# A change to a kernel

A Trainium2 kernel in Tile for eight cores. Each change is traced through the code before it is run; then its result is given, and at the end why.

## The inputs

From the reference program:

~~~python
kernel_name = 'mk_sandwich_d2_jaxref_r8_a08c00'
~~~

The reference program's inputs, by name, type and shape, before any split over the cores:

~~~text
L0_attn_x: bfloat16 [8, 512, 128]
L0_attn_qkv_w: bfloat16 [384, 128]
L0_attn_qkv_b: bfloat16 [384]
L0_attn_out_w: bfloat16 [128, 128]
L0_attn_out_b: bfloat16 [128]
L0_ffn_base_w: bfloat16 [128, 128]
L0_ffn_base_b: bfloat16 [128]
L0_ffn_lora_A: bfloat16 [128, 8]
L0_ffn_lora_B: bfloat16 [8, 8, 128]
L0_ffn_router_w: bfloat16 [8, 128]
L0_ffn_router_b: bfloat16 [8]
L1_attn_time_decay: bfloat16 [128]
L1_attn_time_mix_k: bfloat16 [1, 1, 128]
L1_attn_time_mix_v: bfloat16 [1, 1, 128]
L1_attn_time_mix_r: bfloat16 [1, 1, 128]
L1_attn_Wk: bfloat16 [128, 128]
L1_attn_Wv: bfloat16 [128, 128]
L1_attn_Wr: bfloat16 [128, 128]
L1_attn_Wo: bfloat16 [128, 128]
L1_attn_ln_g: bfloat16 [128]
L1_attn_ln_b: bfloat16 [128]
L1_ffn_W_gate: bfloat16 [128, 8]
L1_ffn_W1: bfloat16 [8, 128, 512]
L1_ffn_b1: bfloat16 [8, 512]
L1_ffn_W2: bfloat16 [8, 512, 128]
L1_ffn_b2: bfloat16 [8, 128]
~~~

## The kernel

This version passes the check below. Parts that the changes do not touch are left out, as marked.

~~~python
import random
from contextlib import ExitStack, contextmanager
import numpy as np
import ml_dtypes
import concourse.tile as tile
from concourse import mybir
F32 = mybir.dt.float32
F16 = mybir.dt.float16
BF16 = mybir.dt.bfloat16
ALU = mybir.AluOpType
ACTF = mybir.ActivationFunctionType
AX = mybir.AxisListType
CORES = ("core_a", "core_b", "hbm")
P = 128
S = 512
NT = 4
H = 16
DH = 8
E = 8
SEED, NOISE = 659798, 0
PRICE = (0.3, 2)
BUSY = 200
EPS = 1e-5
SC = 16.0
BIAS = {'att': (8000, 0, 0, 0), 'chain': (2000, 15000, 153000, 109000), 'exp': (4000, 1000, 4000, -6000)}
def input_shard_spec():
    return {"L0_attn_x": (CORES, None, None)}
def _consts():
    h16 = np.float16
    i = np.arange(P)
    slopes = 0.5 ** np.arange(H)
    ident = np.eye(P)
    center = np.eye(P) - 1.0 / P
    corr = -2.0 * np.maximum(i[:, None] - i[None, :], 0) / SC
    base = np.concatenate([ident, -ident, center, corr], axis=1).astype(h16)
    mdiag = np.exp(-np.abs(i[:, None] - i[None, :])[None] * slopes[:, None, None])
    mdiag = mdiag.reshape(4, 4, P, P).transpose(0, 2, 1, 3).astype(ml_dtypes.bfloat16)
    pos = np.arange(S) / SC
    slope_row = np.zeros((2, 4, 4, 32))
    const_row = np.zeros((2, 4, 4, 32))
    for g in range(4):
        for a in range(4):
            s = slopes[4 * g + a] * SC
            for b, f in ((9, 1.0), (11, -2.0)):
                slope_row[0, g, a, b] = 1
                const_row[0, g, a, b + 1] = 1
                const_row[1, g, a, b] = -s * f
                slope_row[1, g, a, b + 1] = s * f
            const_row[1, g, a, 8] = 1
    sel = np.zeros((P, E, P))
    for e in range(E):
        sel[e, e, P - 1] = 1
        sel[E + e, e, :P - 1] = 1
    return dict(base=base, mdiag=mdiag, pos=pos.reshape(1, S).astype(h16), slope=slope_row.reshape(1, 1024).astype(h16),
                const=const_row.reshape(1, 1024).astype(h16), sel=sel.reshape(P, E * P).astype(h16))
LAT = {
    ("PE", "DVE"): 200, ("PE", "ACT"): 200, ("PE", "POOL"): 200, ("PE", "PE"): 0,
    ("DVE", "PE"): 180, ("DVE", "ACT"): 130, ("DVE", "POOL"): 155, ("DVE", "DVE"): 75, ("DVE", "SP"): 150,
    ("ACT", "PE"): 180, ("ACT", "DVE"): 110, ("ACT", "POOL"): 130, ("ACT", "ACT"): 120,
    ("POOL", "PE"): 180, ("POOL", "DVE"): 90, ("POOL", "ACT"): 130, ("POOL", "POOL"): 60, ("POOL", "SP"): 150,
}
PSUM_NAMES = set()
def _width(ap):
    n = 1
    for d in ap.shape[1:]:
        n *= d
    return n
def _region(ap):
    size = mybir.dt.size(ap.dtype)
    lo = hi = 0
    pat = ap.ap
    row = pat[0][0]
    off = ap.offset % row if row else ap.offset
    for st, n in pat[1:]:
        if st >= 0:
            hi += st * (n - 1)
        else:
            lo += st * (n - 1)
    lo, hi = (off + lo) * size, (off + hi + 1) * size
    if "PSUM" in str(ap.space).upper():
        lo, hi = 0, 4096
        PSUM_NAMES.add(ap.name)
    return ap.name, lo, hi
class Unit:
    __slots__ = ("eng", "calls", "reads", "writes", "dur", "mode", "cols", "weight", "extra", "alt", "link", "follow", "name", "preds", "succs", "level", "start", "end", "tag", "idx")
class Engine:
    def __init__(self, rec, name, real):
        self.rec, self.name, self.real = rec, name, real
    def __getattr__(self, method):
        def call(*a, **k):
            self.rec.add(self, method, a, k)
        return call
class Recorder:
    def __init__(self, nc):
        self.nc = nc
        self.units = []
        self.open = None
        self.tag = None
        self.tensor = Engine(self, "PE", nc.tensor)
        self.vector = Engine(self, "DVE", nc.vector)
        self.scalar = Engine(self, "ACT", nc.scalar)
        self.gpsimd = Engine(self, "POOL", nc.gpsimd)
        self.sync = Engine(self, "SP", nc.sync)
    def new(self, eng):
        u = Unit()
        u.eng, u.calls, u.reads, u.writes, u.dur, u.mode = eng, [], [], [], 0.0, None
        u.cols, u.weight, u.extra, u.alt = [], 0.0, 0.0, None
        u.tag, u.idx, u.name, u.link, u.follow = self.tag, len(self.units), None, None, {}
        u.start = -1
        self.units.append(u)
        return u
    @contextmanager
    def block(self, eng):
        self.open = self.new(eng)
        yield
        self.open = None
    def either(self, link=None, **ways):
        first = None
        for name, way in ways.items():
            u = self.new(name)
            self.open = u
            if way is not None:
                method, a, k = way
                self.add({"DVE": self.vector, "ACT": self.scalar, "POOL": self.gpsimd}[name], method, a, k)
            self.open = None
            if first is None:
                first, u.alt, u.link = u, {}, link
            else:
                self.units.pop()
                first.reads += u.reads
                first.writes += u.writes
            first.alt[name] = (u.calls, u.dur)
            if link is not None and u.calls:
                link.follow[name] = u.dur + 120
        return first
    def relu(self, out, in_):
        self.either(DVE=("tensor_scalar", (out, in_, 0.0, None, ALU.max), {}), ACT=("activation", (out, in_, ACTF.Relu), {}))
    def evac(self, out, in_):
        self.either(DVE=("tensor_copy", (out, in_), {}), ACT=("copy", (out, in_), {}))
    def vp(self, method, *a):
        self.either(DVE=(method, a, {}), POOL=(method, a, {}))
    def custom(self, eng, fn, reads, writes, dur):
        u = self.new(eng)
        u.name = "send"
        u.calls.append(fn)
        u.reads, u.writes, u.dur = [_region(r) for r in reads], [_region(w) for w in writes], dur
    def add(self, eng, method, a, k):
        u = self.open or self.new(eng.name)
        assert u.eng == eng.name
        real = getattr(eng.real, method)
        u.calls.append(lambda: real(*a, **k))
        isap = lambda v: hasattr(v, "ap") and hasattr(v, "offset")
        aps = [v for v in a if isap(v)] + [v for n, v in k.items() if isap(v) and n not in ("out", "accum_out")]
        if "out" in k:
            outs = [k["out"]]
# ... lines 156 to 160 left out
        u.writes += [_region(v) for v in outs]
        if method == "matmul" and k.get("start") is False:
            u.reads.append(_region(outs[0]))
        u.dur += self.cost(u, eng.name, method, outs, aps, dict(k, rest=a))
    def cost(self, u, eng, method, outs, ins, k):
        out = outs[0]
        n = _width(out)
        if method == "dma_start":
# ... lines 169 to 175 left out
                    break
                run *= n
            u.weight = max(10.0, size / (340.0 if run * mybir.dt.size(out.dtype) >= 512 else 180.0))
            return 60.0 if eng == "SP" else 120.0
        if eng == "PE":
            rows = ins[0].shape[0]
            mode = "small" if rows <= 32 else "full"
            extra = 0.0
            if u.mode is None:
                u.mode = [mode, mode]
            elif u.mode[1] != mode:
                extra, u.mode[1] = 108.0, mode
            share = 2 if "tile_position" in k else 1
            u.cols.append(n / share)
            u.weight += n * rows / 128
            u.extra += extra
            return max(27.0, n / 1.2 / share) + extra
        if method == "memset":
            return 60 + n * 1.0
        psum = lambda v: "PSUM" in str(v.space).upper()
        if eng == "ACT":
            if method == "preload_act_table_set":
                return 1300.0
            ptr = sum(hasattr(k.get(x), "ap") for x in ("bias", "scale"))
            return (51 if psum(ins[0]) else 93) + 0.833 * n + 93 * ptr + (93 if "accum_out" in k else 0)
        m = max([n] + [_width(v) for v in ins])
        half = all(mybir.dt.size(v.dtype) == 2 for v in [out] + ins if _width(v) == n)
        ptrs = sum(1 for v in ins[1:] if _width(v) == 1)
        if eng == "POOL":
            if method == "tensor_tensor":
                return 505.0 if k.get("op") == ALU.pow or ALU.pow in k.get("rest", ()) else 145 + 1.85 * n
            return 150 + 0.84 * n + (82 if ptrs < 2 else 318) * ptrs / max(ptrs, 1)
        if method == "bn_stats":
# ... lines 209 to 217 left out
        if method == "tensor_tensor":
            ptrs = 0
        per = 0.52 if half and method != "scalar_tensor_tensor" else 1.04
        if half and method == "tensor_scalar" and not psum(ins[0]):
            per = 0.26
        return 66 + per * n + 62 * ptrs
    def schedule(self):
        units = self.units
        hist = {}
        for u in units:
            u.preds, u.succs = {}, []
            def dep(v):
                if v is not u and v.idx not in u.preds:
                    u.preds[v.idx] = v
                    v.succs.append(u)
            for nm, lo, hi in u.reads:
                for (l, h, v, w) in hist.get(nm, ()):
                    if w and l < hi and lo < h:
                        dep(v)
            for nm, lo, hi in u.writes:
                for (l, h, v, w) in hist.get(nm, ()):
                    if l < hi and lo < h:
                        dep(v)
            for nm, lo, hi in u.reads:
                for (l, h, v, w) in hist.get(nm, ()):
                    if nm in PSUM_NAMES and v.eng != u.eng and l < hi and lo < h:
                        dep(v)
            for nm, lo, hi in u.writes:
                lst = hist.setdefault(nm, [])
                lst[:] = [e for e in lst if not (lo <= e[0] and e[1] <= hi)]
            for nm, lo, hi in u.reads:
                hist.setdefault(nm, []).append((lo, hi, u, False))
            for nm, lo, hi in u.writes:
                hist[nm].append((lo, hi, u, True))
        engines = lambda u: (u.eng,) if not u.alt else (u.link.eng,) if u.link and u.link.start >= 0 else tuple(u.alt)
        lat = lambda e, f: LAT.get((e, f), 150)
        delay = lambda u, v: 0 if u.tag == "load" else min(lat(e, f) for e in engines(u) for f in engines(v))
        for u in reversed(units):
            u.level = u.dur + max([delay(u, v) + v.level for v in u.succs], default=0.0)
        noise = random.Random(SEED)
        for u in units:
            if isinstance(u.tag, tuple):
                u.level += BIAS[u.tag[0]][u.tag[1]]
            elif u.tag == "half":
                u.level += 201000.0
            elif u.tag == "qk":
                u.level += BIAS["att"][0]
            else:
                u.level += 200000.0
            u.level += noise.random() * NOISE
        hw = q = 0.0
        arrive = {}
        done = []
        for u in units:
            if u.tag == "load":
# ... lines 273 to 275 left out
                arrive[u.idx] = q + 900
        free = dict.fromkeys(("PE", "DVE", "ACT", "POOL", "SP"), 0.0)
        mode = "full"
        tick, phase, counts = 8192 / 2.4, 1873.0, {}
# ... lines 280 to 282 left out
        def push(u):
            for e in engines(u):
                t = 0.0
                for v in u.preds.values():
                    t = max(t, v.end + (0 if u.alt and not u.alt.get(e, (0, 1))[1] else 0 if v.tag == "load" else 8000 if v.name == "send" and e == "PE" else lat(v.eng, e)))
                est[u.idx, e] = t
                ready[e].append(u)
        def length(u, e):
            return u.alt[e][1] if u.alt else u.dur
        for u in units:
            if not npred[u.idx]:
                push(u)
        order = []
        exps = sum(1 for u in units if u.eng == "ACT" and u.tag and u.tag[0] == "att")
        while len(order) < len(units):
            best = None
            for e, lst in ready.items():
                if lst:
                    t0 = max(free[e], min(est[u.idx, e] for u in lst))
                    if best is None or t0 < best[0]:
                        best = (t0, e)
            t0, e = best
# ... lines 305 to 346 left out
def kernel(tc, ins, outs):
# ... lines 348 to 351 left out
    with ExitStack() as es:
# ... lines 353 to 355 left out
        def ct(shape, dt, name):
            return cp.tile(shape, dt, name=name)
        def wt(gi, shape, dt, name, bufs=2):
            serial[0] += 1
            return ct(shape, dt, "%s_g%d_%d" % (name, gi, serial[0]))
        sp_banks = [psum.tile([P, 2, 512], F32, name="sp%d" % n) for n in range(2)]
        sm_banks = [psum.tile([P, 512], F32, name="sm%d" % n) for n in range(3)]
        po_bank = psum.tile([P, 512], F32, name="po")
        turn = [0]
        def view(bank, shape, dt=F32):
            n = 1
            for d in shape[1:]:
                n *= d
            ap = bank[0:shape[0], 0:n * mybir.dt.size(dt) // 4]
            if dt != F32:
                ap = ap.bitcast(dt)
            if len(shape) == 3:
                ap = ap.rearrange("p (a b) -> p a b", b=shape[2])
            return ap
        def sp_tile():
            turn[0] += 1
            return sp_banks[turn[0] % 2][:]
        def sm_tile(gi, shape, dt=F32):
            return view((sm_banks + [po_bank])[gi % 4], shape, dt)
        def po_tile(shape):
            return view(po_bank, shape)
# ... lines 382 to 386 left out
        cc = es.enter_context(tc.collective(replica_groups=[list(range(8))], sems=NT + 2,
                                            shared_outs=[e[:] for e in every + again] + [fl_every[:]]))
# ... lines 389 to 446 left out
        b2r = ct([P, P], BF16, "b2r")
        real.gpsimd.memset(b2r[:], 0.0)
        nc.sync.dma_start(out=b2r[0:E, :], in_=ins["L1_ffn_b2"][:, :])
        w2 = ct([P, E, 4, P], BF16, "w2")
# ... lines 451 to 455 left out
        nc.vector.memset(ones[:], 1.0)
        nhalf = ct([P, 8], F32, "nhalf")
        nc.gpsimd.memset(nhalf[:], -0.5)
        reps = ct([P, 1], F32, "reps")
        nc.gpsimd.memset(reps[:], float(np.sqrt(EPS / P)))
        NST = 36
        stt = ct([P, NST, 9], F32, "stt")
        nc.gpsimd.memset(stt[:, :, 6:9], 0.0)
        nc.gpsimd.memset(stt[:, :, 8:9], EPS * P)
        st_i = [0]
        vA = ct([P, NT, H, 9], F16, "vA")
        nc.gpsimd.memset(vA[:, :, :, 8:9], 1.0)
        xcT = ct([P, S + 1], F16, "xcT")
        nc.gpsimd.memset(xcT[:, 0:1], 0.0)
        gsA = ct([P, NT, P], F16, "gsA")
        nc.gpsimd.memset(gsA[:], 0.0)
        rowc = ct([P, P], F16, "rowc")
        nc.gpsimd.memset(rowc[:], 0.0)
        xmT = ct([P, NT, P], F16, "xmT")
        nc.gpsimd.memset(xmT[:], 1.0)
        tdf = ct([P, P], F32, "tdf")
        nc.gpsimd.memset(tdf[:], 1.0)
        pw = po_tile([P, S])
        def keep_warm(n):
            for _ in range(n):
                nc.tensor.matmul(pw[:, 0:256], warm[:, 0:P], warm[:, 0:256], start=True, stop=True)
        keep_warm(14)
        mv0 = ct([P, NT, 2], F32, "mv0")
        rs0 = ct([P, NT], F32, "rs0")
        for hf in (slice(0, 2), slice(2, 4)):
            nc.tag = "half" if hf.start == 0 else "start"
            for t in range(hf.start, hf.stop):
                nc.vector.bn_stats(stt[:, t, 0:6], x_sb[:, t, :])
            for t in range(hf.start, hf.stop):
                nc.vector.bn_aggr(mv0[:, t, :], stt[:, t, :])
            nc.scalar.activation(rs0[:, hf], mv0[:, hf, 1], ACTF.Ln)
            nc.scalar.activation(rs0[:, hf], rs0[:, hf], ACTF.Exp, scale=-0.5)
        st_i[0] = NT
        nbias = ct([P, NT], F32, "nbias")
        nc.gpsimd.tensor_scalar(nbias[:], mv0[:, :, 0], -float(P) ** -0.5, float(np.sqrt(EPS / P)), ALU.mult, ALU.add)
        wv = ct([P, P], F16, "wv")
        pt = sm_tile(0, [P, 384])
        pts = pt[:].rearrange("p (a t) -> p t a", t=3)
        for t in range(3):
            nc.tensor.matmul(pts[:, t, :], qkvw[:, t * P:(t + 1) * P], ident, start=True, stop=False)
            nc.tensor.matmul(pts[:, t, :], qkvw[:, t * P + 127:t * P + 128].to_broadcast([P, P]), nident, start=False, stop=True)
        keep_warm(3)
        ptv = pt[:].rearrange("p (h c) -> p h c", c=24)
        isq = 1.0 / float(np.sqrt(8.0))
        nc.scalar.mul(wqk[0:127, 0, :, 0:DH], ptv[0:127, :, 0:8], isq)
        nc.scalar.copy(wqk[0:127, 1, :, 0:DH], ptv[0:127, :, 8:16])
        nc.scalar.copy(wv[:].rearrange("p (h c) -> p h c", c=8), ptv[:, :, 16:24])
        xn0 = ct([P, NT, P], F16, "xn0")
        for hf in range(2):
            nc.tag = "half" if hf == 0 else "start"
            tp0 = sm_tile(1, [P, 256], F16) if hf == 0 else sp_banks[0][:, 0, 0:128].bitcast(F16)
            for t in range(2 * hf, 2 * hf + 2):
                nc.vector.tensor_scalar(xn0[:, t, :], x_sb[:, t, :], mv0[:, t, 0:1], rs0[:, t:t + 1], ALU.subtract, ALU.mult)
                nc.tensor.transpose(tp0[:, (t % 2) * P:(t % 2 + 1) * P], xn0[:, t, :], ident)
            nc.evac(xnT[0:127, hf * 256:(hf + 1) * 256], tp0[0:127, :])
        bv = brow[:].rearrange("o (h c) -> o h c", c=24)
        cr = crow[:].rearrange("o (w h c) -> o w h c", w=2, h=H)
        nc.gpsimd.tensor_scalar(cr[:, 0, :, 0:DH], bv[:, :, 0:8], isq, 1.0, ALU.mult, ALU.mult)
        nc.gpsimd.tensor_copy(cr[:, 1, :, 0:DH], bv[:, :, 8:16])
        pc = sm_tile(2, [P, 8])
        for n in range(8):
# ... lines 522 to 527 left out
        def qk_group(g):
            for w, dst, cuts in ((1, kT, ((0, 256, 512) if g == 0 else (0, 512),)), (0, qT, (0, 128, 512) if g < 2 else (0, 512))):
                if w == 1:
                    for lo, hi in zip(cuts[0], cuts[0][1:]):
                        qk_part(g, w, dst, lo, hi, (lo, hi))
                else:
                    qk_part(g, w, dst, 0, S, cuts)
        def qk_part(g, w, dst, lo, hi, cuts):
            ps = sm_tile(slot[0] % 3, [P, S])
            slot[0] += 1
            nc.tensor.matmul(ps[:, lo:hi], wqk[:, w, 4 * g:4 * g + 4, :], xnT[:, lo:hi], start=True, stop=True)
            cc_ = ccol[:, 4 * w + g:4 * w + g + 1]
            for a, b in zip(cuts, cuts[1:]):
                if w == 0 and a:
                    nc.tag = "qk"
                nc.either(DVE=("tensor_scalar", (dst[:, g, a:b], ps[:, a:b], cc_, None, ALU.add), {}),
                          ACT=("activation", (dst[:, g, a:b], ps[:, a:b], ACTF.Identity), dict(bias=cc_)))
# ... lines 545 to 554 left out
        W = {}
        def prep_a():
            woT = ct([P, P], F16, "woT")
            bvf = ct([P, 1], F16, "bvf")
            nc.vector.tensor_copy(bvf[:], bcol[:, 2:3])
            ps = sm_tile(0, [P, 2, P])
            nc.tensor.matmul(ps[:, 0, :], sqw[:, 0, :], center, start=True, stop=True)
            nc.vector.tensor_copy(woT[:], ps[:, 0, :])
            nc.tensor.matmul(ps[0:1, 1, :], bcol[:, 0:1], center, start=True, stop=False)
            nc.tensor.matmul(ps[0:1, 1, :], bvf[:], woT[:], start=False, stop=True)
            nc.vector.tensor_copy(rowc[0:1, :], ps[0:1, 1, :])
            W.update(woT=woT)
        def prep_b():
            pre = ct([P, 144], F16, "pre")
            lBT = ct([P, 64], F16, "lBT")
            ps = sm_tile(1, [P, 208])
            nc.tensor.matmul(ps[:, 0:P], sqw[:, 1, :], center, start=True, stop=True)
            nc.tensor.matmul(ps[:, P:P + 8], rw[:], ident[0:8, 0:8], start=True, stop=True)
            nc.tensor.matmul(ps[:, 144:208], lB[:], ident[0:64, 0:64], start=True, stop=True)
            nc.vector.tensor_copy(pre[:, 0:136], ps[:, 0:136])
            nc.vector.tensor_copy(pre[:, 136:144], la[:])
            nc.vector.tensor_scalar(lBT[:], ps[:, 144:208], 2.0, None, ALU.mult)
            ps = sm_tile(1, [P, 144])
            nc.tensor.matmul(ps[:], center, pre[:], start=True, stop=True)
            wLB = ct([P, 144], F16, "wLB")
            nc.evac(wLB[:], ps[:])
            ps = sm_tile(2, [65, P])
            nc.tensor.matmul(ps[0:64, :], lBT[:], center, start=True, stop=True)
            nc.tensor.matmul(ps[64:65, :], bcol[:, 1:2], center, start=True, stop=True)
            lB2 = ct([65, P], F16, "lB2")
            nc.evac(lB2[:], ps[:])
            W.update(wLB=wLB, lB2=lB2)
        def prep_c():
            vecf = ct([P, 9], F32, "vecf")
            nc.vector.tensor_copy(vecf[:, 0:6], vec[:])
            nc.vector.tensor_scalar(vecf[:, 6:9], vec[:, 1:4], -1.0, 1.0, ALU.mult, ALU.add)
            td = ct([P, 1], F32, "td")
            nc.scalar.activation(td[:], vecf[:, 0:1], ACTF.Exp)
            nc.gpsimd.tensor_scalar(tdf[:], tdf[:], td[:], 1.0, ALU.mult, ALU.mult)
            ps = sm_tile(2, [P, 4, P])
            for n in range(3):
                nc.tensor.matmul(ps[:, n, :], sqw[:, 2 + n, :], ident, start=True, stop=True)
            nc.tensor.matmul(ps[:, 3, :], sqw[:, 5, :], center, start=True, stop=True)
            wmix = ct([P, 3, 2, P], F16, "wmix")
            for n in range(3):
                nc.vector.tensor_scalar(wmix[:, n, 0, :], ps[:, n, :], vecf[:, 1 + n:2 + n], None, ALU.mult)
                nc.vector.tensor_scalar(wmix[:, n, 1, :], ps[:, n, :], vecf[:, 6 + n:7 + n], None, ALU.mult)
            wrT = ct([P, P], F16, "wrT")
            nc.evac(wrT[:], ps[:, 3, :])
            W.update(vecf=vecf, wmix=wmix, wrT=wrT)
        def prep_d():
            wgf = ct([P, E], F32, "wgf")
            nc.vector.tensor_tensor(wgf[:], wg[:, 0, :], wg[:, 1, :], ALU.subtract)
            wgh = ct([P, 2, E], F16, "wgh")
            nc.vector.tensor_copy(wgh[:, 0, :], wgf[:])
            nc.vector.tensor_tensor(wgh[:, 1, :], wgf[:], wgh[:, 0, :], ALU.subtract)
            W.update(wgh=wgh)
            for e in range(E):
                nc.vp("tensor_tensor", w1p[0:127, e, :], w1[0:127, e, :], w1l[0:127, e, :], ALU.subtract)
        num = ct([P, S], F32, "num")
        den = ct([P, S], F32, "den")
        def stats1(src, eps=True):
            k = st_i[0]
            st_i[0] += 1
            mv = ct([P, 2], F32, "mv%d" % k)
            nc.vector.bn_stats(stt[:, k, 0:6], src)
            nc.vector.bn_aggr(mv[:], stt[:, k, 0:9 if eps else 6])
            return mv
        def var0(gi, src, eps=True, bias=None):
            k = st_i[0]
            st_i[0] += 1
            mv = ct([P, 2], F32, "mv%d" % k)
            junk = wt(gi, [P, P], F16, "junk")
            first = nc.either(DVE=("bn_stats", (stt[:, k, 0:6], src), {}),
                              ACT=("activation", (junk[:], src, ACTF.Square),
                                   dict(scale=float(P) ** -0.5, bias=bias if bias is not None else reps[:] if eps else 0.0,
                                        accum_out=mv[:, 1:2])))
            nc.either(link=first, DVE=("bn_aggr", (mv[:], stt[:, k, 0:9 if eps else 6]), {}), ACT=None)
            return mv
        def power(out, v):
            first = nc.either(POOL=("tensor_tensor", (out, v, nhalf[:, 0:1], ALU.pow), {}), ACT=("activation", (out, v, ACTF.Ln), {}))
            nc.either(link=first, POOL=None, ACT=("activation", (out, out, ACTF.Exp), dict(scale=-0.5)))
        def rstd1(v):
            rs = ct([P, 1], F32, "rs%d" % st_i[0])
            power(rs[:], v)
            return rs
        pr_ring = [ct([P, 2, 512], BF16, "pr%d" % n) for n in range(6)]
        prt = [0]
        h_ring = [ct([P, 2, 4, P], BF16, "hT%d" % n) for n in range(4)]
        ht = [0]
        fl_mine = ct([P, 2], BF16, "fl_mine")
        nc.gpsimd.memset(fl_mine[:], 0.0)
        rcA = ct([P, NT, H], F32, "rcA")
        def safe_flag():
            ok = ct([P, NT, H], F32, "ok")
            nc.vector.tensor_scalar(ok[:], rcA[:], 1e-30, None, ALU.is_ge)
            cnt = ct([P, 1], F32, "cnt")
            nc.vector.scalar_tensor_tensor(ok[:], rcA[:], 1e26, ok[:], ALU.is_le, ALU.mult, accum_out=cnt[:])
            nc.vector.tensor_copy(fl_mine[:, 0:1], cnt[:])
            def put():
                inc = cc.remote_dma_broadcast_einops(fl_every[:], fl_mine[:], remote_sem=cc.sems[NT], repeat="R p f -> S p R f")
                cc.wait_inc(cc.sems[NT], inc, acquire=[fl_every[:]])
            nc.custom("POOL", put, [fl_mine[:]], [fl_every[:]], 500.0)
        def all_safe():
            pf = sm_tile(0, [1, 16])
            nc.tensor.matmul(pf[:], ones[:, 0:1], fl_every[:], start=True, stop=True)
            tot = ct([1, 1], F32, "tot")
            nc.vector.tensor_reduce(tot[:], pf[:], AX.X, ALU.add)
            fl = ct([1, 1], mybir.dt.int32, "fl")
            nc.vector.tensor_copy(fl[:], tot[:])
            return fl
        def attention(gi):
            po = po_tile([P, H, 9])
            def pv_block(hp, pr):
                with nc.block("PE"):
                    for a in range(2):
                        h = 2 * hp + a
                        for kt in range(NT):
                            nc.tensor.matmul(po[:, h, :], pr[:, a, kt * P:(kt + 1) * P], vA[:, kt, h, :],
                                             start=(h == 0 and kt == 0), stop=(kt == NT - 1), skip_group_check=True)
            queue = []
            for hp in range(8):
# ... lines 677 to 679 left out
                with nc.block("PE"):
                    for kt in range(NT):
                        kr = 13 if gi < kt else 11 if gi > kt else 9
                        for a in range(2):
                            h = 2 * hp + a
                            g, r = h // 4, 32 * (h % 4)
                            nc.tensor.matmul(sp[:, a, kt * P:(kt + 1) * P],
                                             kT[r:r + kr, g, kt * P:(kt + 1) * P], qT[r:r + kr, g, gi * P:(gi + 1) * P],
                                             start=(kt == 0), stop=(kt == NT - 1), skip_group_check=True, tile_position=(r, 0))
                nc.scalar.activation(pr[:], sp[:], ACTF.Exp)
                dg = pr[:, :, gi * P:(gi + 1) * P]
                nc.vp("tensor_tensor", dg, dg, mdiag[:, 2 * hp:2 * hp + 2, :], ALU.mult)
                queue.append((hp, pr))
                if len(queue) > 2:
# ... lines 694 to 697 left out
            nc.vector.reciprocal(rc, po[:, :, 8])
            o_sb = wt(gi, [P, P], F16, "o_sb")
            nc.vector.tensor_tensor(o_sb[:].rearrange("p (h c) -> p h c", c=8), po[:, :, 0:8],
                                    rc.unsqueeze(2).to_broadcast([P, H, 8]), ALU.mult)
            return o_sb
        def att_out(gi, o_sb):
            tp = sm_tile(gi, [P, P], F16)
            nc.tensor.transpose(tp[:], o_sb[:], ident)
            oT = wt(gi, [P, P], F16, "oT")
            nc.evac(oT[:], tp[:])
            py = sm_tile(gi, [P, P])
            nc.tensor.matmul(py[:], oT[:], W["woT"][:], start=True, stop=False)
            nc.tensor.matmul(py[:], ones[:], rowc[:], start=False, stop=True)
            return post_ln(gi, py[:], x_sb[:, gi, :])
        def post_ln(gi, ps, xprev):
            rs = rstd1(var0(gi, ps)[:, 1:2])
            xo = wt(gi, [P, P], F16, "xo", bufs=3)
            nc.vector.scalar_tensor_tensor(xo[:], ps, rs[:], xprev, ALU.mult, ALU.add)
            return xo
        def lora(gi, x1):
            tp = sm_tile(gi, [P, P], F16)
            nc.tensor.transpose(tp[:], x1[:], ident)
            xT = wt(gi, [P, P], F16, "xT")
            nc.evac(xT[:], tp[:])
            mv = var0(gi, x1[:], bias=nbias[:, gi:gi + 1])
            rs = rstd1(mv[:, 1:2])
            og = wt(gi, [P, 65], F16, "og")
            nc.gpsimd.tensor_tensor(og[:, 64:65], mv[:, 1:2], rs[:], ALU.mult)
            pl = sm_tile(gi, [P, 16])
            nc.tensor.matmul(pl[:], xT[:], W["wLB"][:, 128:144], start=True, stop=True)
            lg = wt(gi, [P, E], F32, "lg")
            nc.vector.scalar_tensor_tensor(lg[:], pl[:, 0:8], rs[:], rbB[:], ALU.mult, ALU.add)
            nmx = wt(gi, [P, 1], F32, "nmx")
            nc.vector.tensor_reduce(nmx[:], lg[:], AX.X, ALU.max, negate=True)
            eg = wt(gi, [P, E], F32, "eg")
            sg = wt(gi, [P, 1], F32, "sg")
            nc.scalar.activation(eg[:], lg[:], ACTF.Exp, bias=nmx[:], accum_out=sg[:])
            rg = wt(gi, [P, 1], F32, "rg")
            nc.vector.reciprocal(rg[:], sg[:])
            nc.vector.scalar_tensor_tensor(og[:, 0:64].rearrange("p (e r) -> p e r", e=E), eg[:].unsqueeze(2).to_broadcast([P, E, 8]),
                                           rg[:], pl[:, 8:16].unsqueeze(1).to_broadcast([P, E, 8]), ALU.mult, ALU.mult)
            tp = sm_tile(gi, [65, P], F16)
            nc.tensor.transpose(tp[:], og[:], ident)
            ogT = wt(gi, [65, P], F16, "ogT")
            nc.evac(ogT[:], tp[:])
            py = sm_tile(gi, [P, P])
            nc.tensor.matmul(py[:], xT[:], W["wLB"][:, 0:128], start=True, stop=False)
            nc.tensor.matmul(py[:], ogT[:], W["lB2"][:], start=False, stop=True)
            m2 = var0(gi, py[:], eps=False)
            ve = wt(gi, [P, 1], F32, "ve")
            nc.gpsimd.tensor_scalar(ve[:], mv[:, 1:2], EPS, m2[:, 1:2], ALU.mult, ALU.add)
            r2 = rstd1(ve[:])
            xo = wt(gi, [P, P], F16, "xo", bufs=3)
            nc.vector.scalar_tensor_tensor(xo[:], py[:], r2[:], x1[:], ALU.mult, ALU.add)
            return xo
        def rwkv(gi, x2):
            tok = slice(gi * P, (gi + 1) * P)
            mv = var0(gi, x2[:], bias=nbias[:, gi:gi + 1])
            ve = wt(gi, [P, 1], F32, "ve")
            nc.gpsimd.tensor_scalar(ve[:], mv[:, 1:2], 1.0 + EPS, -EPS, ALU.mult, ALU.add)
            rs = wt(gi, [P, 1], F32, "rs")
            power(rs[:], ve[:])
            xn = wt(gi, [P, P], F16, "xn")
            nc.vp("tensor_scalar", xn[:], x2[:], mv0[:, gi, 0:1], rs[:], ALU.subtract, ALU.mult)
            tp = sm_tile(gi, [P, P], F16)
            nc.tensor.transpose(tp[:], xn[:], ident)
            xc = xcT[:, 1 + gi * P: 1 + (gi + 1) * P]
            nc.either(DVE=("tensor_scalar", (xc, tp[:], W["vecf"][:, 4:5], W["vecf"][:, 5:6], ALU.mult, ALU.add), {}),
                      ACT=("activation", (xc, tp[:], ACTF.Identity), dict(scale=W["vecf"][:, 4:5], bias=W["vecf"][:, 5:6])))
            xl = xcT[:, tok]
            pk = sm_tile(gi, [P, 3, P])
            for n in (0, 2, 1):
                nc.tensor.matmul(pk[:, n, :], W["wmix"][:, n, 0, :], xc, start=True, stop=False)
                nc.tensor.matmul(pk[:, n, :], W["wmix"][:, n, 1, :], xl, start=False, stop=True)
            ek = wt(gi, [P, P], F32, "ek")
            nc.scalar.activation(ek[:], pk[:, 0, :], ACTF.Exp)
            er = wt(gi, [P, P], F32, "er")
            nc.scalar.activation(er[:], pk[:, 2, :], ACTF.Exp, scale=-1.0)
            nc.vp("tensor_scalar", er[:], er[:], 1.0, 1.0, ALU.mult, ALU.add)
            kv = wt(gi, [P, P], F32, "kv")
            nc.vector.tensor_tensor_scan(den[:, tok], tdf[:], ek[:], 0.0 if gi == 0 else den[:, gi * P - 1:gi * P], ALU.mult, ALU.add)
            nc.vector.tensor_tensor(kv[:], pk[:, 1, :], ek[:], ALU.mult)
            dd = wt(gi, [P, P], F32, "dd")
            nc.vector.scalar_tensor_tensor(dd[:], den[:, tok], 1e-8, er[:], ALU.add, ALU.mult)
            nc.vector.tensor_tensor_scan(num[:, tok], tdf[:], kv[:], 0.0 if gi == 0 else num[:, gi * P - 1:gi * P], ALU.mult, ALU.add)
            rd = wt(gi, [P, P], F32, "rd")
            nc.scalar.activation(rd[:], dd[:], ACTF.Ln)
            nc.scalar.activation(rd[:], rd[:], ACTF.Exp, scale=-1.0)
            zT = wt(gi, [P, P], F16, "zT")
            nc.vp("tensor_tensor", zT[:], num[:, tok], rd[:], ALU.mult)
            py = sm_tile(gi, [P, P])
            nc.tensor.matmul(py[:], zT[:], W["wrT"][:], start=True, stop=True)
            return post_ln(gi, py[:], x2[:])
        def gates(gi, x3):
            mv = stats1(x3[:])
            rs = rstd1(mv[:, 1:2])
            xn = wt(gi, [P, P], F16, "xn")
            nc.vp("tensor_scalar", xn[:], x3[:], mv[:, 0:1], None, ALU.subtract)
            tp = sm_tile(gi, [P, P], F16)
            nc.tensor.transpose(tp[:], xn[:], ident)
            xm = xmT[:, gi, :]
            nc.evac(xm[0:127, :], tp[0:127, :])
            pg = sm_tile(gi, [P, E])
            nc.tensor.matmul(pg[:], xm, W["wgh"][:, 0, :], start=True, stop=False)
            nc.tensor.matmul(pg[:], xm, W["wgh"][:, 1, :], start=False, stop=True)
            m8 = wt(gi, [P, 8], F32, "m8")
            nc.vector.max(m8[:], pg[:])
            nm = wt(gi, [P, 1], F32, "nm")
            nc.vector.tensor_scalar(nm[:], m8[:, 0:1], -1.0, rs[:], ALU.mult, ALU.mult)
            eg = wt(gi, [P, E], F32, "eg2")
            nc.scalar.activation(eg[:], pg[:], ACTF.Exp, bias=nm[:], scale=rs[:])
            gs = gsA[:, gi, :]
            sg = wt(gi, [P, 1], F32, "sg2")
            nc.vector.scalar_tensor_tensor(gs[:, 0:E], pg[:], m8[:, 1:2], eg[:], ALU.is_ge, ALU.mult, accum_out=sg[:])
            nc.vector.tensor_scalar(gs[:, E:2 * E], gs[:, 0:E], rs[:], None, ALU.mult)
            epsg = wt(gi, [P, 1], F32, "epsg")
            nc.gpsimd.tensor_tensor(epsg[:], sg[:], sg[:], ALU.mult)
            nc.gpsimd.tensor_scalar(epsg[:], epsg[:], EPS * E * E, 1.0, ALU.mult, ALU.mult)
            tp = sm_tile(gi, [P, P], F16)
            nc.tensor.transpose(tp[:], gs, ident)
            gsT = wt(gi, [P, P], F16, "gsT", bufs=1)
            nc.evac(gsT[:], tp[:])
            xg = wt(gi, [P, E, P], F16, "xg", bufs=1)
            for hf in range(2):
                pb = sm_tile(gi, [P, 4, P])
                with nc.block("PE"):
                  for e in range(4):
                    nc.tensor.matmul(pb[:, e, :], sel[:, 4 * hf + e, :], gsT[:], start=True, stop=True)
                nc.vector.tensor_tensor(xg[:, 4 * hf:4 * hf + 4, :], pb[:], xm.unsqueeze(1).to_broadcast([P, 4, P]), ALU.mult)
            return gsT, xg, epsg
        def experts(gi, x3, gsT, xg, epsg):
            p2 = sm_tile(gi, [P, P])
            nc.tensor.matmul(p2[:], gsT[:], b2r[:], start=True, stop=False, skip_group_check=True)
            def second(e, hT):
                for a in range(2):
                    with nc.block("PE"):
                        for c in range(4):
                            nc.tensor.matmul(p2[:], hT[:, a, c, :], w2[:, e + a, c, :], start=False, stop=(e + a == E - 1 and c == 3),
                                             skip_group_check=True)
            queue = []
            for e in range(0, E, 2):
                ph = sp_tile()
                for a in range(2):
                    w1v = w1p[:, e + a, :].rearrange("k (p c) -> k c p", c=4)
                    with nc.block("PE"):
                        for c in range(4):
                            nc.tensor.matmul(ph[:, a, c * P:(c + 1) * P], w1v[:, c, :], xg[:, e + a, :], start=True, stop=True)
                ht[0] += 1
                hT = h_ring[ht[0] % len(h_ring)]
                nc.relu(hT[:].rearrange("p a c f -> p a (c f)"), ph)
                queue.append((e, hT))
                if len(queue) > 1:
                    second(*queue.pop(0))
            for q in queue:
                second(*q)
            mv = stats1(p2[:], eps=False)
            rs = wt(gi, [P, 1], F32, "rsy")
            ve = mv[:, 1:2]
            first = nc.either(ACT=("activation", (rs[:], ve, ACTF.Ln), dict(bias=epsg[:])), POOL=("tensor_tensor", (rs[:], ve, epsg[:], ALU.add), {}))
            nc.either(link=first, ACT=("activation", (rs[:], rs[:], ACTF.Exp), dict(scale=-0.5)),
                      POOL=("tensor_tensor", (rs[:], rs[:], nhalf[:, 0:1], ALU.pow), {}))
            yn = wt(gi, [P, P], F16, "yn")
            nc.vector.tensor_scalar(yn[:], p2[:], mv[:, 0:1], rs[:], ALU.subtract, ALU.mult)
            fin = ct([P, P], BF16, "fin%d" % gi)
            nc.vp("tensor_tensor", fin[:], yn[:], x3[:], ALU.add)
            return fin
        fins = []
        def send(gi, fin):
            fins.append(fin)
            def put():
                inc = cc.remote_dma_broadcast_einops(every[gi][:], fin[:], remote_sem=cc.sems[gi], repeat="R (p t) f -> S p R t f", sizes={"t": 2})
                cc.wait_inc(cc.sems[gi], inc, acquire=[every[gi][:]])
            nc.custom("POOL", put, [fin[:]], [every[gi][:]], 500.0)
            nc.sync.dma_start(out=out[:, gi * P:(gi + 1) * P, :].rearrange("r (p t) d -> p r (t d)", t=2),
                              in_=every[gi][:].rearrange("p r t d -> p r (t d)"))
        def chain(gi, o_sb):
            x3 = rwkv(gi, lora(gi, att_out(gi, o_sb)))
            return (x3,) + gates(gi, x3)
        prep_a()
        prep_b()
        prep_c()
        prep_d()
        O = []
        X = []
        def run_attention(gi):
            nc.tag = ("att", gi)
            O.append(attention(gi))
        def run_chain(gi):
            nc.tag = ("chain", gi)
            X.append(chain(gi, O[gi]))
        def run_experts(gi):
            nc.tag = ("exp", gi)
            send(gi, experts(gi, *X[gi]))
        run_attention(0)
        for gi in range(NT):
# ... lines 893 to 898 left out
        for gi in range(NT):
            if gi == NT - 1:
                nc.tag = ("exp", gi)
                fl = all_safe()
            run_experts(gi)
        def guarded_attention():
            for gi in range(NT):
                po = po_tile([P, H, 9])
                for h in range(H):
# ... lines 908 to 918 left out
                    real.vector.tensor_reduce(nmx[:], sc, AX.X, ALU.max, negate=True)
                    real.scalar.activation(pq[:], sc, ACTF.Exp, bias=nmx[:])
                    tp = view(sm_banks[h % 2], [P, NT, P], F16)
                    for kt in range(NT):
                        real.tensor.transpose(tp[:, kt, :], pq[:, kt * P:(kt + 1) * P], ident)
                    real.vector.tensor_copy(pT[:], tp)
                    for kt in range(NT):
                        real.tensor.matmul(po[:, h, :], pT[:, kt, :], vA[:, kt, h, :],
                                           start=(h == 0 and kt == 0), stop=(kt == NT - 1), skip_group_check=True)
                rc = rcA[:, gi, :]
                real.vector.reciprocal(rc, po[:, :, 8])
# ... lines 930 to 955 left out
~~~

## The check

Each version is built for the chip and then run in the instruction-level simulator with its race detector on. The run must end, and the outputs must be finite and agree with the reference within bounds. A version can fail by a data race, a semaphore race, a deadlock, NaN or inf, wrong values, a read of memory that it has not written, or a refusal by the build. The simulator fills memory that was never written with NaN and refuses most reads of bytes that still belong to an earlier tile. Tile gives a tile its slot at its first write; tiles of one tag take their slots in the order in which the code first writes them, while other ready work may be reordered; a deadlock over slots is found when the kernel is built. The race detector takes semaphore waits and drains, with what follows from them, as order. Queue order serves between TensorE's matmuls and transposes, except in the row-tile case below; on another engine it does not order a compute instruction's write after an earlier compute instruction's read, whatever the distance. It also counts as data races, when nothing orders them, two engines on one PSUM bank and 32-partition quadrant, reads included; two matmuls from different row tiles of one tiling mode into one bank and quadrant; and two Pool instructions in which different Q7 cores both read or both write the same 16 partitions, the cores being counted from each operand's start partition. A wait on an engine's compute instruction covers its earlier compute instructions. Most reads of SBUF or PSUM bytes last written under another tensor's name are refused, padding included.

## Change 1, to the kernel above

~~~diff
--- before.py
+++ after.py
@@ -632,7 +632,7 @@
             nc.either(link=first, DVE=("bn_aggr", (mv[:], stt[:, k, 0:9 if eps else 6]), {}), ACT=None)
             return mv
         def power(out, v):
-            first = nc.either(POOL=("tensor_tensor", (out, v, nhalf[:, 0:1], ALU.pow), {}), ACT=("activation", (out, v, ACTF.Ln), {}))
+            first = nc.either(POOL=("tensor_scalar", (out, v, 0.0, -0.5, ALU.add, ALU.pow), {}), ACT=("activation", (out, v, ACTF.Ln), {}))
             nc.either(link=first, POOL=None, ACT=("activation", (out, out, ACTF.Exp), dict(scale=-0.5)))
         def rstd1(v):
             rs = ct([P, 1], F32, "rs%d" % st_i[0])
~~~

### Trace

1. The diff has one hunk, in `power(out, v)`. The Pool way of the first `nc.either` changes from `tensor_tensor` with `nhalf[:, 0:1]` and `ALU.pow` to `tensor_scalar` with immediates 0.0 and -0.5 and ops `ALU.add`, `ALU.pow`. It touches `out` and `v`, both fp32 [128, 1] in SBUF, and drops one read of `nhalf`. No PSUM bank, semaphore, tag or shape changes.

2. Callers. `rstd1(v)` makes `rs` by `ct([P, 1], F32, "rs%d" % st_i[0])` and calls `power(rs[:], v)`. It is reached from `post_ln`, `lora` (`mv[:, 1:2]`, then `ve[:]`) and `gates`. `rwkv` calls `power(rs[:], ve[:])` directly. Every `v` is fp32, width 1, in SBUF, and never the same tile as `out`. GpSimd cannot touch PSUM by the Trainium skill's PSUM page; `mv`, `ve` and `rs` all come from `ct`, the pool `cp`, while PSUM views come from `psum.tile`. That rule is met.

3. Argument order. Does (out, v, 0.0, -0.5, add, pow) match the signature? `nc.gpsimd.tensor_scalar(ve[:], mv[:, 1:2], EPS, m2[:, 1:2], ALU.mult, ALU.add)` has output, input, scalar1, scalar2, op0, op1. The new call therefore gives (v + 0.0) ** -0.5. Base and exponent are the right way round, since the stream is the left operand, as in `vecf[:, 6:9]` = vec * -1 + 1 and in `ALU.subtract` of the mean.

4. Values. Old: v ** -0.5 with `nhalf` memset to -0.5. New: adding 0.0 in fp32 leaves v unchanged, and -0.5 is exact as an immediate. Can v be zero or negative? For `post_ln` with `eps` true, the DVE way aggregates the extra triple carrying `EPS * P`, and the ACT way uses `reps` as bias. In `rwkv`, `ve` is mv * (1 + EPS) - EPS, the same before and after. The base is the same number in each form, so no new NaN arises.

5. Legality on Pool. `ALU.pow` already runs on GpSimd in `experts`, as `nhalf[:, 0:1], ALU.pow` in a `tensor_tensor`; a two-op `tensor_scalar` with immediates runs there in `nbias`. The combination, pow as the second op of a Pool `tensor_scalar`, appears nowhere in the printed lines. The Trainium skill does not say whether it is admitted. This remains a residual risk of a refusal, without a printed line that makes it one.

6. Recording. `add` collects reads from values having `ap` and `offset`; 0.0 and -0.5 have neither. Some of its output selection is left out. With `out` positional, as in `relu` and `vp` calls of the same form, the unit reads `v` and writes `out`. `either` merges these with the ACT way's regions, which are the same two. The linked unit with `POOL=None` has no calls and only follows when Pool was chosen.

7. Cost. Old Pool cost: `return 505.0`. New: the method is not `tensor_tensor`, `ins` is [v], so `ptrs` is 0, and the result is 150 + 0.84 = 150.84. The ACT way is 93 + 0.833, with a second ACT unit behind it. Pool may now be picked more often and the emission order shifts. Parts of `schedule` are left out.

8. Can the shift break order? A unit is pushed once its predecessors are done, judging by `npred`, and predecessors come from recorded regions: RAW, WAR and WAW, plus cross-engine PSUM reads widened to the whole bank by `lo, hi = 0, 4096`. For the changed unit on chain 0, middle chain 2 and chain 3, the predecessor is the writer of `mv`/`ve` and the successor is the reader of `rs`. Those edges do not depend on duration, and Tile adds semaphores from the emitted accesses.

9. Slots. Do reordered first writes deadlock? `wt` appends `serial[0]` to each name, so its tiles do not share a tag; `rs%d` uses `st_i[0]`, incremented before each `rstd1` by `var0` or `stats1`. In `lora`, the second `rstd1` follows the second `var0`, so its number differs. In `rwkv` the `rs` is a `wt` tile. The rings are fixed tiles guarded by dependencies.

10. Pool neighbours. Both operands start at partition 0 and cover 128, so core k touches only 16k to 16k+15; the preceding Pool write of `ve` is core-aligned as well, and Tile waits for it. The sends remain ordered by `fin` and `every[gi]`; the Pool wait depends only on peers running the same program.

11. Weighing. No fault follows from the printed lines. The riskiest new element is pow as op1 of a Pool `tensor_scalar`; its operands are closed by the fp32 SBUF `ct` tiles, its op only by pow's use elsewhere on Pool. The forecast is a pass, with a build refusal as the main alternative.

Verdict before the run: it passes the check (chance of passing: 76 in 100).

### Result

The version was refused by the build.

~~~text
AssertionError: tensor_scalar on nc.gpsimd: op0=add and op1=pow must each be one of bypass, add, subtract, mult, max, min, is_equal, is_gt, is_ge, is_le, is_lt, the Pool engine's TENSOR_SCALAR op set (neuron-cc: NCC_IXCG966 "Instruction engine check failed (Pool)"; a bit-vector op pair is a Vector-engine-only form there, NCC_IBIR766). not_equal and the bit-vector ops run on nc.vector.tensor_scalar; divide, pow, mod and abs_max on neither engine's tensor_scalar
~~~

## Why change 1 failed

Another version passed the same check. Against the failing version (the hunks that bear on the fault; 12 others are left out):

~~~diff
--- before.py
+++ after.py
@@ -632,8 +640,12 @@
             nc.either(link=first, DVE=("bn_aggr", (mv[:], stt[:, k, 0:9 if eps else 6]), {}), ACT=None)
             return mv
         def power(out, v):
-            first = nc.either(POOL=("tensor_scalar", (out, v, 0.0, -0.5, ALU.add, ALU.pow), {}), ACT=("activation", (out, v, ACTF.Ln), {}))
+            first = nc.either(POOL=("tensor_tensor", (out, v, nhalf[:, 0:1], ALU.pow), {}), ACT=("activation", (out, v, ACTF.Ln), {}))
             nc.either(link=first, POOL=None, ACT=("activation", (out, out, ACTF.Exp), dict(scale=-0.5)))
+        def power_eps(out, v, eps):
+            first = nc.either(ACT=("activation", (out, v, ACTF.Ln), dict(bias=eps)), POOL=("tensor_tensor", (out, v, eps, ALU.add), {}))
+            nc.either(link=first, ACT=("activation", (out, out, ACTF.Exp), dict(scale=-0.5)),
+                      POOL=("tensor_tensor", (out, out, nhalf[:, 0:1], ALU.pow), {}))
         def rstd1(v):
             rs = ct([P, 1], F32, "rs%d" % st_i[0])
             power(rs[:], v)
~~~

The message names the rule. A `tensor_scalar` on `nc.gpsimd` may use only bypass, add, subtract, mult, max, min and the compares is_equal, is_gt, is_ge, is_le and is_lt, and `pow` is accepted on neither engine's `tensor_scalar`. The changed line in `power` passes `("tensor_scalar", (out, v, 0.0, -0.5, ALU.add, ALU.pow), {})` as the POOL way, which is exactly the pair the message prints, op0=add and op1=pow.

`either` only stores the call as a closure; `add` builds `lambda: real(*a, **k)`. The assertion therefore comes once a unit built by `power` has been given to Pool and its closure is called. The message does not name which unit; in the printed lines `power` is called only from `rstd1` and from `rwkv`.

The passing version puts back `("tensor_tensor", (out, v, nhalf[:, 0:1], ALU.pow), {})`. There the exponent comes from the `nhalf` tile, and pow is an op of `tensor_tensor`, which the message's rule on `tensor_scalar` does not reach; that version passed with it as the Pool way. Its new helper `power_eps` likewise keeps add and pow in two separate `tensor_tensor` calls. This cures the fault: the refused instruction form is gone, and the value v ** -0.5 is the same.

On a chip. The build refuses this version, so no program exists and nothing reaches a chip.

The trace in hindsight. Step 5 went wrong. It saw that "pow as the second op of a Pool `tensor_scalar`, appears nowhere in the printed lines", called that a residual risk, and let pow in a `tensor_tensor` in `experts` stand for the op in another instruction. Op sets belong to the instruction, and a two-op `tensor_scalar` with mult and add shows nothing about pow.

The printed code pointed to the gap. The kernel keeps a whole tile, `nhalf`, filled with -0.5 only to feed pow through `tensor_tensor`, though an immediate would be simpler. The cost line `k.get("op") == ALU.pow` prices pow under `tensor_tensor` alone, and the printed `tensor_scalar` calls that go or may go to Pool use only mult, add and subtract. That is evidence, not proof; the op list itself stands in the message.

Step 11 named a build refusal as the main alternative, yet the forecast gave a pass 76. Step 7's 150.84 recounts correctly, and a cheaper Pool way may have made the refused call more likely to be chosen; the lines that choose are left out. Step 10 was also wrong to speak of a Pool wait for the sends: `cc.wait_inc` as called in `put` only declares that the semaphore will gain a count and holds no engine, and this core's later accesses to `every[gi]` wait for it. That slip has no part in the refusal.

To carry over. When a change moves an ALU op such as `pow` from one GpSimd instruction to another, check the op set of the new instruction on that engine. An op accepted in `tensor_tensor` says nothing about `tensor_scalar`.
